# First raw Bass version of the fused DLRM tower: embedding gathers, pairwise interactions and a three-layer MLP, pipelined over two slots per block with hand-placed semaphores

A Trainium2 kernel in raw Bass, reviewed for correctness before it was run.

## The reference

~~~python
import numpy as np
import jax
import jax.numpy as jnp
def _softmax(x, axis=-1):
    return jax.nn.softmax(x, axis=axis)
def _gelu(x):
    return jax.nn.gelu(x, approximate=True)
def _silu(x):
    return jax.nn.silu(x)
def _sigmoid(x):
    return jax.nn.sigmoid(x)
def _layernorm(x, axis=-1, eps=1e-05):
    m = jnp.mean(x, axis=axis, keepdims=True)
    v = jnp.var(x, axis=axis, keepdims=True)
    return (x - m) / jnp.sqrt(v + eps)
def _scatter_add(tgt, idx, src, axis=0):
    return tgt.at[idx].add(src)
def _segment_sum(src, seg, n):
    return jax.ops.segment_sum(src, seg, n)
kernel_name = 'mk_dlrm_tower_d1_rec_r8_507c0c'
def setup_inputs(seed: int=0):
    np.random.seed(seed)
    _w = jnp.asarray
    def _rec_inputs():
        import jax
        import jax.numpy as jnp
        _tk = jax.random.key(seed)
        ids = jnp.stack([jax.random.randint(jax.random.fold_in(_tk, 200 + f), (2048,), 0, v, jnp.int32) for f, v in enumerate([1000, 1250, 125000, 1250, 1000, 1250, 12500, 1250, 12500, 12500, 12500, 12500, 1000, 1250, 12500, 1250, 1250, 1000, 1000, 12500, 12500, 1000, 1250, 1250, 1250, 1000])], axis=1)
        tbl_0 = 0.05 * jax.random.normal(jax.random.fold_in(_tk, 500 + 0), (1000, 128), jnp.float32)
        tbl_1 = 0.05 * jax.random.normal(jax.random.fold_in(_tk, 500 + 1), (1250, 128), jnp.float32)
        tbl_2 = 0.05 * jax.random.normal(jax.random.fold_in(_tk, 500 + 2), (125000, 128), jnp.float32)
        tbl_3 = 0.05 * jax.random.normal(jax.random.fold_in(_tk, 500 + 3), (1250, 128), jnp.float32)
        tbl_4 = 0.05 * jax.random.normal(jax.random.fold_in(_tk, 500 + 4), (1000, 128), jnp.float32)
        tbl_5 = 0.05 * jax.random.normal(jax.random.fold_in(_tk, 500 + 5), (1250, 128), jnp.float32)
        tbl_6 = 0.05 * jax.random.normal(jax.random.fold_in(_tk, 500 + 6), (12500, 128), jnp.float32)
        tbl_7 = 0.05 * jax.random.normal(jax.random.fold_in(_tk, 500 + 7), (1250, 128), jnp.float32)
        tbl_8 = 0.05 * jax.random.normal(jax.random.fold_in(_tk, 500 + 8), (12500, 128), jnp.float32)
        tbl_9 = 0.05 * jax.random.normal(jax.random.fold_in(_tk, 500 + 9), (12500, 128), jnp.float32)
        tbl_10 = 0.05 * jax.random.normal(jax.random.fold_in(_tk, 500 + 10), (12500, 128), jnp.float32)
        tbl_11 = 0.05 * jax.random.normal(jax.random.fold_in(_tk, 500 + 11), (12500, 128), jnp.float32)
        tbl_12 = 0.05 * jax.random.normal(jax.random.fold_in(_tk, 500 + 12), (1000, 128), jnp.float32)
        tbl_13 = 0.05 * jax.random.normal(jax.random.fold_in(_tk, 500 + 13), (1250, 128), jnp.float32)
        tbl_14 = 0.05 * jax.random.normal(jax.random.fold_in(_tk, 500 + 14), (12500, 128), jnp.float32)
        tbl_15 = 0.05 * jax.random.normal(jax.random.fold_in(_tk, 500 + 15), (1250, 128), jnp.float32)
        tbl_16 = 0.05 * jax.random.normal(jax.random.fold_in(_tk, 500 + 16), (1250, 128), jnp.float32)
        tbl_17 = 0.05 * jax.random.normal(jax.random.fold_in(_tk, 500 + 17), (1000, 128), jnp.float32)
        tbl_18 = 0.05 * jax.random.normal(jax.random.fold_in(_tk, 500 + 18), (1000, 128), jnp.float32)
        tbl_19 = 0.05 * jax.random.normal(jax.random.fold_in(_tk, 500 + 19), (12500, 128), jnp.float32)
        tbl_20 = 0.05 * jax.random.normal(jax.random.fold_in(_tk, 500 + 20), (12500, 128), jnp.float32)
        tbl_21 = 0.05 * jax.random.normal(jax.random.fold_in(_tk, 500 + 21), (1000, 128), jnp.float32)
        tbl_22 = 0.05 * jax.random.normal(jax.random.fold_in(_tk, 500 + 22), (1250, 128), jnp.float32)
        tbl_23 = 0.05 * jax.random.normal(jax.random.fold_in(_tk, 500 + 23), (1250, 128), jnp.float32)
        tbl_24 = 0.05 * jax.random.normal(jax.random.fold_in(_tk, 500 + 24), (1250, 128), jnp.float32)
        tbl_25 = 0.05 * jax.random.normal(jax.random.fold_in(_tk, 500 + 25), (1000, 128), jnp.float32)
        _rk = jax.random.fold_in(_tk, 7)
        r_dense_x = -0.000514642 + 1.00011 * jax.random.normal(jax.random.fold_in(_rk, 101), (2048, 128), jnp.float32)
        W_top1 = 0.0456912 * jax.random.normal(jax.random.fold_in(_tk, 801), (479, 512), jnp.float32)
        W_top2 = 0.0441942 * jax.random.normal(jax.random.fold_in(_tk, 802), (512, 256), jnp.float32)
        W_top3 = 0.0625 * jax.random.normal(jax.random.fold_in(_tk, 803), (256, 1), jnp.float32)
        b_top1 = jnp.zeros((512,), jnp.float32)
        b_top2 = jnp.zeros((256,), jnp.float32)
        return (r_dense_x, ids, tbl_0, tbl_1, tbl_2, tbl_3, tbl_4, tbl_5, tbl_6, tbl_7, tbl_8, tbl_9, tbl_10, tbl_11, tbl_12, tbl_13, tbl_14, tbl_15, tbl_16, tbl_17, tbl_18, tbl_19, tbl_20, tbl_21, tbl_22, tbl_23, tbl_24, tbl_25, W_top1, b_top1, W_top2, b_top2, W_top3)
    r_dense_x, ids, tbl_0, tbl_1, tbl_2, tbl_3, tbl_4, tbl_5, tbl_6, tbl_7, tbl_8, tbl_9, tbl_10, tbl_11, tbl_12, tbl_13, tbl_14, tbl_15, tbl_16, tbl_17, tbl_18, tbl_19, tbl_20, tbl_21, tbl_22, tbl_23, tbl_24, tbl_25, W_top1, b_top1, W_top2, b_top2, W_top3 = _rec_inputs()
    def _L0_rec_setup():
        import jax, jax.numpy as jnp
        import numpy as np
        F = 26
        D = 128
        B = 2048
        _TRIU_I, _TRIU_J = np.triu_indices(F + 1, k=1)
        _TRIU_I = jnp.asarray(_TRIU_I)
        _TRIU_J = jnp.asarray(_TRIU_J)
        key = jax.random.key(seed)
        k1, k2 = jax.random.split(key)
        sparse_x = jax.random.normal(k1, (B, F, D), dtype=jnp.float32)
        dense_x = jax.random.normal(k2, (B, D), dtype=jnp.float32)
        return {'sparse_x': sparse_x, 'dense_x': dense_x}
    _L0_rec_all = _L0_rec_setup()
    _L0_rec_in = {k: v for k, v in _L0_rec_all.items() if k in ()}
    del _L0_rec_all
    return {'r_dense_x': r_dense_x, 'ids': ids, 'tbl_0': tbl_0, 'tbl_1': tbl_1, 'tbl_2': tbl_2, 'tbl_3': tbl_3, 'tbl_4': tbl_4, 'tbl_5': tbl_5, 'tbl_6': tbl_6, 'tbl_7': tbl_7, 'tbl_8': tbl_8, 'tbl_9': tbl_9, 'tbl_10': tbl_10, 'tbl_11': tbl_11, 'tbl_12': tbl_12, 'tbl_13': tbl_13, 'tbl_14': tbl_14, 'tbl_15': tbl_15, 'tbl_16': tbl_16, 'tbl_17': tbl_17, 'tbl_18': tbl_18, 'tbl_19': tbl_19, 'tbl_20': tbl_20, 'tbl_21': tbl_21, 'tbl_22': tbl_22, 'tbl_23': tbl_23, 'tbl_24': tbl_24, 'tbl_25': tbl_25, 'W_top1': W_top1, 'b_top1': b_top1, 'W_top2': W_top2, 'b_top2': b_top2, 'W_top3': W_top3}
def reference(r_dense_x, ids, tbl_0, tbl_1, tbl_2, tbl_3, tbl_4, tbl_5, tbl_6, tbl_7, tbl_8, tbl_9, tbl_10, tbl_11, tbl_12, tbl_13, tbl_14, tbl_15, tbl_16, tbl_17, tbl_18, tbl_19, tbl_20, tbl_21, tbl_22, tbl_23, tbl_24, tbl_25, W_top1, b_top1, W_top2, b_top2, W_top3):
    import jax
    import jax.numpy as jnp
    def _L0_rec_ref(sparse_x, dense_x):
        import jax, jax.numpy as jnp
        import numpy as np
        F = 26
        D = 128
        B = 2048
        _TRIU_I, _TRIU_J = np.triu_indices(F + 1, k=1)
        _TRIU_I = jnp.asarray(_TRIU_I)
        _TRIU_J = jnp.asarray(_TRIU_J)
        combined = jnp.concatenate([sparse_x, dense_x[:, None, :]], axis=1)
        interact = jnp.einsum('bfd,bgd->bfg', combined, combined)
        return interact[:, _TRIU_I, _TRIU_J]
    e = jnp.stack([tbl_0[ids[:, 0]], tbl_1[ids[:, 1]], tbl_2[ids[:, 2]], tbl_3[ids[:, 3]], tbl_4[ids[:, 4]], tbl_5[ids[:, 5]], tbl_6[ids[:, 6]], tbl_7[ids[:, 7]], tbl_8[ids[:, 8]], tbl_9[ids[:, 9]], tbl_10[ids[:, 10]], tbl_11[ids[:, 11]], tbl_12[ids[:, 12]], tbl_13[ids[:, 13]], tbl_14[ids[:, 14]], tbl_15[ids[:, 15]], tbl_16[ids[:, 16]], tbl_17[ids[:, 17]], tbl_18[ids[:, 18]], tbl_19[ids[:, 19]], tbl_20[ids[:, 20]], tbl_21[ids[:, 21]], tbl_22[ids[:, 22]], tbl_23[ids[:, 23]], tbl_24[ids[:, 24]], tbl_25[ids[:, 25]]], axis=1)
    z = _L0_rec_ref(e, r_dense_x)
    z = z.reshape(z.shape[0], -1)
    h = jnp.concatenate([z, r_dense_x], axis=1)
    h = jnp.maximum(h @ W_top1 + b_top1, 0.0)
    h = jnp.maximum(h @ W_top2 + b_top2, 0.0)
    y = h @ W_top3
    return y
_drawn_inputs = setup_inputs
def setup_inputs(seed=0):
    import zlib
    import numpy as np
    out = dict(_drawn_inputs(seed))
    spreads = {'b_top1': (0.0, 0.1), 'b_top2': (0.0, 0.1)}
    factors = {}
    for name, (base, spread) in spreads.items():
        noise = np.random.default_rng([zlib.crc32(name.encode()), seed]).standard_normal(out[name].shape)
        drawn = base * np.exp(spread * noise) if base else spread * noise
        out[name] = jnp.asarray(drawn.astype(out[name].dtype))
    for name, factor in factors.items():
        out[name] = (out[name] * factor).astype(out[name].dtype)
    return out
~~~

## The kernel

A first version; none has passed the check yet.

The kernel gathers 26 embedding rows per sample, adds the dense row, transposes each feature on TensorE and forms all pairwise dot products with one small matmul per sample. VectorE lays the products out as `z` with the pair index on partitions, so that the first MLP layer is eight accumulating matmuls against a re-laid `w1`. Two 128-sample slots make a block, and on TensorE the MLP of block i-1 runs between the transposes and the interactions of slot 0 of block i. All eight PSUM banks are used: two for transposes, four for interactions and two for the MLP.

~~~python
from contextlib import ExitStack
import concourse.bass as bass
from concourse import mybir
F32 = mybir.dt.float32
I32 = mybir.dt.int32
ALU = mybir.AluOpType
ACT = mybir.ActivationFunctionType
P = 128
ROWS = (1000, 1250, 125000, 1250, 1000, 1250, 12500, 1250, 12500, 12500, 12500, 12500, 1000,
        1250, 12500, 1250, 1250, 1000, 1000, 12500, 12500, 1000, 1250, 1250, 1250, 1000)
NF = len(ROWS)
FS = NF + 2
PER_BANK = 4
NGROUP = (NF + PER_BANK) // PER_BANK
NQ = 4
QUAD = P // NQ
GW = (NF + NQ - 1) // NQ
NSLOT = 2
H1, H2 = 512, 256
NH1, NH2 = H1 // P, H2 // P
def pair_rows():
    rows = [[-1] * GW for _ in range(P)]
    n = 0
    for f in range(NF + 1):
        for g in range(f + 1, NF + 1):
            q, j = divmod(g - 1, GW)
            rows[32 * q + f][j] = n
            n += 1
    return rows, n
def build(nc, ids, tables, dense, w1, b1, w2, b2, w3, ident, limit, out):
    batch = dense.shape[0]
    ntile = batch // P
    nblock = ntile // NSLOT
    BLK = NSLOT * P
    NSTEP = GW + 1
    with ExitStack() as ctx:
        def sb(name, shape, dt=F32):
            return ctx.enter_context(nc.sbuf_tensor(name, shape, dt))
        def psum(name, shape):
            return ctx.enter_context(nc.psum_tensor(name, shape, F32))
        def sem(name):
            return ctx.enter_context(nc.semaphore(name))
        ids_raw = sb("ids_raw", [P, ntile, NF], I32)
        ids_neg = sb("ids_neg", [P, ntile, NF], I32)
        ids_ok = sb("ids_ok", [P, ntile, NF], I32)
        lim = sb("lim", [P, NF], I32)
        idx = [sb(f"idx{s}", [P, NF], I32) for s in range(NSLOT)]
        emb = [sb(f"emb{s}", [P, NF + 1, P]) for s in range(NSLOT)]
        embT = [sb(f"embT{s}", [P, P, FS]) for s in range(NSLOT)]
        z = sb("z", [P, NSTEP, BLK])
        w1_sb = sb("w1_sb", [P, NSTEP, H1])
        w2_sb = sb("w2_sb", [P, NH1, H2])
        w3_sb = sb("w3_sb", [P, NH2])
        b1_sb = sb("b1_sb", [P, NH1])
        b2_sb = sb("b2_sb", [P, NH2])
        ident_sb = sb("ident_sb", [P, P])
        h1 = sb("h1", [P, NH1, BLK])
        h2 = sb("h2", [P, NH2, BLK])
        y = sb("y", [1, batch])
        tp = [psum(f"tp{k}", [P, PER_BANK, P]) for k in range(2)]
        zp = [psum(f"zp{s}", [P, QUAD, 32]) for s in range(NSLOT)]
        hp = [psum(f"hp{k}", [P, 2, BLK]) for k in range(2)]
        ids_in = sem("ids_in")
        weights_in = sem("weights_in")
        ident_in = sem("ident_in")
        clamp = sem("clamp")
        z_zero = sem("z_zero")
        idx_ready = [sem(f"idx_ready{s}") for s in range(NSLOT)]
        gathered = [[sem(f"gathered{s}_{g}") for g in range(NGROUP)] for s in range(NSLOT)]
        dense_in = [sem(f"dense_in{s}") for s in range(NSLOT)]
        transposed = [sem(f"transposed{s}") for s in range(NSLOT)]
        tp_full = [sem(f"tp_full{k}") for k in range(2)]
        tp_free = [sem(f"tp_free{k}") for k in range(2)]
        interacted = [sem(f"interacted{s}") for s in range(NSLOT)]
        z_ready = [sem(f"z_ready{s}") for s in range(NSLOT)]
        h1_full = sem("h1_full")
        h1_ready = sem("h1_ready")
        h2_full = sem("h2_full")
        h2_ready = sem("h2_ready")
        y_full = sem("y_full")
        y_ready = sem("y_ready")
        stored = sem("stored")
        def members(g):
            return range(PER_BANK * g, min(PER_BANK * (g + 1), NF + 1))
        def copies_before(s, g):
            return sum((NGROUP * s + g) % 2 == n % 2 for n in range(NGROUP * s + g))
        def copies_per_block(k):
            return sum(n % 2 == k for n in range(NGROUP * NSLOT))
        dense_v = dense.rearrange("(t p) d -> t p d", p=P)
        block = ctx.enter_context(nc.Block())
        @block.sync
        def _(sp):
            sp.dma_start(ids_raw[:], ids).then_inc(ids_in, 16)
            sp.dma_start(lim[:], limit).then_inc(ids_in, 16)
            sp.dma_start(w1_sb[:], w1).then_inc(weights_in, 16)
            with nc.sync.Fori(0, nblock) as i:
                for s in range(NSLOT):
                    sp.wait_ge(transposed[s], i)
                    sp.dma_start(emb[s][:, NF, :], dense_v[i * NSLOT + s, :, :]
                                 ).then_inc(dense_in[s], 16)
            sp.wait_ge(y_ready, nblock)
            sp.dma_start(out.rearrange("b o -> o b"), y[:]).then_inc(stored, 16)
            sp.wait_ge(stored, 16)
        @block.gpsimd
        def _(pool):
            with nc.gpsimd.Fori(0, nblock) as i:
                for s in range(NSLOT):
                    pool.wait_ge(ids_in, 32)
                    pool.wait_ge(idx_ready[s], i + 1)
                    pool.wait_ge(transposed[s], i)
                    for f in range(NF):
                        nc.gpsimd.indirect_dma_start(
                            emb[s][:, f, :], None, tables[f],
                            bass.IndirectOffsetOnAxis(idx[s][:, f:f + 1], 0),
                        ).then_inc(gathered[s][f // PER_BANK], 16)
        @block.scalar
        def _(act):
            act.dma_start(ident_sb[:], ident).then_inc(ident_in, 16)
            act.dma_start(w2_sb[:], w2).then_inc(weights_in, 16)
            act.dma_start(w3_sb[:], w3).then_inc(weights_in, 16)
            act.dma_start(b1_sb[:], b1).then_inc(weights_in, 16)
            act.dma_start(b2_sb[:], b2).then_inc(weights_in, 16)
            def copy_tile(s, i):
                act.wait_ge(z_ready[s], i)
                for g in range(NGROUP):
                    k = (NGROUP * s + g) % 2
                    m = members(g)
                    act.wait_ge(tp_full[k], i * copies_per_block(k) + (copies_before(s, g) + 1))
                    nc.scalar.copy(embT[s][:, :, m[0]:m[-1] + 1].rearrange("d b f -> d f b"),
                                   tp[k][:, 0:len(m), :]).then_inc(tp_free[k], 1)
            def mlp(j):
                for m in range(NH1):
                    act.wait_ge(h1_full, j * NH1 + (m + 1))
                    nc.scalar.activation(h1[:, m, :], hp[m % 2][:, m // 2, :], ACT.Relu,
                                         bias=b1_sb[:, m:m + 1]).then_inc(h1_ready, 1)
                for n in range(NH2):
                    act.wait_ge(h2_full, j * NH2 + (n + 1))
                    nc.scalar.activation(h2[:, n, :], hp[n % 2][:, 0, :], ACT.Relu,
                                         bias=b2_sb[:, n:n + 1]).then_inc(h2_ready, 1)
                act.wait_ge(y_full, j + 1)
                nc.scalar.copy(y[:, bass.ds(j * BLK, BLK)], hp[0][0:1, 1, :]).then_inc(y_ready, 1)
            copy_tile(0, 0)
            act.wait_ge(weights_in, 80)
            copy_tile(1, 0)
            with nc.scalar.Fori(1, nblock) as i:
                copy_tile(0, i)
                mlp(i - 1)
                copy_tile(1, i)
            mlp(nblock - 1)
        @block.vector
        def _(dve):
            dve.wait_ge(ids_in, 32)
            lim_b = lim[:, None, :].broadcast_to([P, ntile, NF])
            nc.vector.tensor_scalar(ids_neg[:], ids_raw[:], 0, None, ALU.is_lt).then_inc(clamp, 1)
            dve.wait_ge(clamp, 1)
            nc.vector.tensor_tensor(ids_neg[:], ids_neg[:], lim_b, ALU.mult).then_inc(clamp, 1)
            dve.wait_ge(clamp, 2)
            nc.vector.tensor_tensor(ids_ok[:], ids_raw[:], ids_neg[:], ALU.add).then_inc(clamp, 1)
            nc.vector.tensor_scalar(lim[:], lim[:], 1, None, ALU.subtract).then_inc(clamp, 1)
            dve.wait_ge(clamp, 4)
            nc.vector.tensor_tensor(ids_ok[:], ids_ok[:], lim_b, ALU.min).then_inc(clamp, 1)
            dve.wait_ge(clamp, 5)
            nc.vector.tensor_scalar(ids_ok[:], ids_ok[:], 0, None, ALU.max).then_inc(clamp, 1)
            dve.wait_ge(clamp, 6)
            nc.vector.memset(z[:], 0.0).then_inc(z_zero, 1)
            dve.wait_ge(z_zero, 1)
            with nc.vector.Fori(0, nblock) as i:
                for s in range(NSLOT):
                    dve.wait_ge(transposed[s], i)
                    nc.vector.tensor_copy(idx[s][:], ids_ok[:, bass.ds(i * NSLOT + s, 1), :]
                                          ).then_inc(idx_ready[s], 1)
                for s in range(NSLOT):
                    dve.wait_ge(interacted[s], i + 1)
                    for c in range(NQ):
                        for q in range(NQ):
                            w = min(GW, NF - GW * q)
                            nc.vector.tensor_copy(
                                z[32 * q:32 * q + NF, 0:w, P * s + QUAD * c:P * s + QUAD * (c + 1)],
                                zp[s][32 * c:32 * c + NF, :, GW * q:GW * q + w].rearrange("f u g -> f g u"))
                    nc.vector.tensor_copy(z[:, GW, P * s:P * (s + 1)], embT[s][:, :, NF]
                                          ).then_inc(z_ready[s], 1)
        @block.tensor
        def _(pe):
            def transpose_tile(s, i):
                for g in range(NGROUP):
                    k = (NGROUP * s + g) % 2
                    m = members(g)
                    n = sum(f < NF for f in m)
                    pe.wait_ge(gathered[s][g], i * (16 * n) + 16 * n)
                    if m[-1] == NF:
                        pe.wait_ge(dense_in[s], i * 16 + 16)
                    pe.wait_ge(tp_free[k], i * copies_per_block(k) + copies_before(s, g))
                    for f in m:
                        last = nc.tensor.transpose(tp[k][:, f - m[0], :], emb[s][:, f, :], ident_sb[:])
                    last.then_inc(tp_full[k], 1)
            def interact_tile(s, i, after=None):
                for k in range(2):
                    done = copies_before(s, NGROUP - 1 - ((NGROUP * (s + 1) - 1) % 2 != k)) + 1
                    pe.wait_ge(tp_free[k], i * copies_per_block(k) + done)
                pe.wait_ge(z_ready[s], i)
                for u in range(QUAD):
                    for c in range(NQ):
                        b = QUAD * c + u
                        last = nc.tensor.matmul(zp[s][32 * c:32 * c + NF, u, 0:NF],
                                                embT[s][:, b, 0:NF], embT[s][:, b, 1:NF + 1],
                                                start=True, stop=True)
                        if after is not None and u == c == 0:
                            last.then_inc(transposed[after], 1)
                last.then_inc(interacted[s], 1)
            def mlp(j, after=None):
                for s in range(NSLOT):
                    pe.wait_ge(z_ready[s], j + 1)
                for m in range(NH1):
                    if m == 2:
                        pe.wait_ge(y_ready, j)
                    for k in range(NSTEP):
                        last = nc.tensor.matmul(hp[m % 2][:, m // 2, :], w1_sb[:, k, P * m:P * (m + 1)],
                                                z[:, k, :], start=(k == 0), stop=(k == NSTEP - 1))
                        if after is not None and m == k == 0:
                            last.then_inc(transposed[after], 1)
                    last.then_inc(h1_full, 1)
                for n in range(NH2):
                    for m in range(NH1):
                        if n == 0:
                            pe.wait_ge(h1_ready, j * NH1 + (m + 1))
                        last = nc.tensor.matmul(hp[n % 2][:, 0, :], w2_sb[:, m, P * n:P * (n + 1)],
                                                h1[:, m, :], start=(m == 0), stop=(m == NH1 - 1))
                    last.then_inc(h2_full, 1)
                for n in range(NH2):
                    pe.wait_ge(h2_ready, j * NH2 + (n + 1))
                    last = nc.tensor.matmul(hp[0][0:1, 1, :], w3_sb[:, n:n + 1], h2[:, n, :],
                                            start=(n == 0), stop=(n == NH2 - 1))
                last.then_inc(y_full, 1)
            pe.wait_ge(ident_in, 16)
            transpose_tile(0, 0)
            interact_tile(0, 0, after=0)
            transpose_tile(1, 0)
            interact_tile(1, 0, after=1)
            pe.wait_ge(weights_in, 80)
            with nc.tensor.Fori(1, nblock) as i:
                transpose_tile(0, i)
                mlp(i - 1, after=0)
                interact_tile(0, i)
                transpose_tile(1, i)
                interact_tile(1, i, after=1)
            mlp(nblock - 1)
def kernel(**inputs):
    import numpy as np
    import concourse.bacc as bacc
    from concourse.bass_utils import run_bass_kernel_spmd
    ids = np.asarray(inputs["ids"])
    batch = ids.shape[0]
    w1 = np.asarray(inputs["W_top1"])
    rows, npair = pair_rows()
    w1_laid = np.zeros((P, GW + 1, H1), w1.dtype)
    for p in range(P):
        for j in range(GW):
            if rows[p][j] >= 0:
                w1_laid[p, j] = w1[rows[p][j]]
    w1_laid[:, GW] = w1[npair:]
    arrays = {
        "ids": np.ascontiguousarray(ids.reshape(batch // P, P, NF).transpose(1, 0, 2)),
        "dense": np.ascontiguousarray(inputs["r_dense_x"]),
        "w1": w1_laid,
        "b1": np.ascontiguousarray(np.asarray(inputs["b_top1"]).reshape(NH1, P).T),
        "w2": np.ascontiguousarray(np.asarray(inputs["W_top2"]).reshape(NH1, P, H2).transpose(1, 0, 2)),
        "b2": np.ascontiguousarray(np.asarray(inputs["b_top2"]).reshape(NH2, P).T),
        "w3": np.ascontiguousarray(np.asarray(inputs["W_top3"]).reshape(NH2, P).T),
        "ident": np.eye(P, dtype=np.float32),
        "limit": np.ascontiguousarray(np.broadcast_to(np.array(ROWS, np.int32), (P, NF))),
    }
    for f in range(NF):
        arrays[f"tbl_{f}"] = np.ascontiguousarray(inputs[f"tbl_{f}"])
    nc = bacc.Bacc("TRN2", target_bir_lowering=False, num_devices=1)
    ap = {name: nc.dram_tensor(name, a.shape, mybir.dt.from_np(a.dtype), kind="ExternalInput").ap()
          for name, a in arrays.items()}
    out = nc.dram_tensor("out", (batch, 1), F32, kind="ExternalOutput").ap()
    build(nc, ap["ids"], [ap[f"tbl_{f}"] for f in range(NF)], ap["dense"], ap["w1"], ap["b1"],
          ap["w2"], ap["b2"], ap["w3"], ap["ident"], ap["limit"], out)
    r = run_bass_kernel_spmd(nc, [arrays], core_ids=[0])
    return r.results[0]["out"]
~~~

## The check

The check is the build for the chip, then a run in the instruction-level simulator with its race detector on. The run must end, and the outputs must be finite and agree with the reference within bounds. The ways it can end:

A. it passes
B. a data race: two accesses to the same memory (SBUF, PSUM or DRAM) that nothing orders, a PSUM bank conflict among them
C. a semaphore race: a wait that different increments can meet, or an increment or clear that is not ordered with a wait and can change what the wait sees
D. deadlock or hang: instructions wait on each other for ever, whether the build finds the cycle, the simulator stops, or the run times out
E. NaN or inf turns up in an output or on the way
F. wrong values: finite, but they differ from the reference by more than the check allows
G. a read of memory that was never written or still holds another tile's data, or an access out of bounds
H. the build refuses the kernel: no space, an operand or instruction that the hardware rules do not allow, or a check of the builder such as low-precision accumulation
I. the chip stops the program with an error

## The review, before the run

**Space.** SBUF comes to roughly 106 KB per partition. PSUM is `tp` 2×2 KiB, `zp` 2×4 KiB and `hp` 2×2 KiB, which is exactly eight aligned banks.

**Layout.** `pair_rows` sends (f, g) to partition 32q+f, step j, with g-1 = 7q+j. The z copies use widths 7, 7, 7, 5, which match. Unused rows carry zero weights, and those never written are zero from the memset. There are 351 pairs, so `w1[npair:]` is 128 rows. Safe.

**Gathers.** `emb[s]` and `idx[s]` are rewritten only after `transposed[s] >= i`. That semaphore rises on the first matmul after the transposes, and PE completes in order. It totals 8: one in the prelude and one per trip for i=1..7. `gathered` gains 64 per trip (32 for group 6), matching `16 * n`. Safe.

**tp.** There are seven uses per bank per block. `interact_tile` waits for 7i+4 and 7i+3 in slot 0, and for 7i+7 on both banks in slot 1, which matches the parity of groups 0..13. Safe.

**embT and zp.** ACT waits `z_ready[s] >= i`. This follows DVE's last read of both buffers, and DVE itself waited on `interacted`. PE waits on the same semaphore before writing `zp`. Safe.

**z.** DVE rewrites slot s after `interacted[s] >= i+1`, which PE issues after `mlp(i-1)`. Safe.

**Clamp chain, weights, identity.** Each dependent DVE step waits on `clamp`. `weights_in` totals 5×16 = 80. Safe.

**Deadlock.** DVE copies both index tiles of trip i before waiting for `interacted`. From DVE, PE's mlp(i-1) needs only the `z_ready` of trip i-1. ACT's order (copy 0, mlp, copy 1) matches PE's. No cycle found.

**hp, the place that deserves the least trust.** Each `hp[k]` is one bank with two halves, and the waits protect halves:
- PE writes m=0 to `hp[0]` half 0, m=1 to `hp[1]` half 0, m=2 to `hp[0]` half 1 and m=3 to `hp[1]` half 1.
- ACT reads each result after `h1_full`.
- Before m=2 the only wait is `pe.wait_ge(y_ready, j)`, which covers the previous block's y. Nothing makes PE wait for `h1_ready >= 4j+1`, so its write to `hp[0]` half 1 is unordered with ACT's read of half 0.
- m=3 against ACT's read of m=1 has the same gap in `hp[1]`.
- Layer two, n=0, starts in `hp[0]` half 0 after only `h1_ready >= 4j+1`, while ACT may still be reading m=2 from half 1.

The bytes are disjoint. The Trainium skill's PSUM page says that a TensorE write and a ScalarE read in one bank and quadrant collide even at disjoint columns, and asks for semaphores by bank and quadrant. Both accesses here span all 128 partitions.

Timing probably keeps them apart: m=1 is eight matmuls, while the activation reads 256 columns. No semaphore guarantees it, and a detector that works from ordering would report it in the first `mlp`. The needed wait is `h1_ready >= j*NH1 + m-1` for m ≥ 2, plus `h1_ready >= j*NH1 + 3` before n=0.

Elsewhere `hp` is ordered. The y matmul waits on `h2_ready`. The next block's m=0 follows ACT's y copy through the `tp_free` waits of slot 1.

**Builder risks.** `tensor_copy(idx[s][:], ids_ok[:, bass.ds(...), :])` pairs [128,26] with [128,1,26]. The interaction matmuls write at start partition 96, which the TensorE page lists as a legal column position. Either could be refused, but neither seems likely.

**Numerics.** Everything but the ids and their limits is fp32. PSUM groups in one bank never interleave, and each opens with `start`. Ids stay below 2^24, so the fp32 clamp arithmetic is exact.

A 0.23, B 0.58, C 0.02, D 0.02, E 0.01, F 0.02, G 0.02, H 0.09, I 0.01

Forecast: B

## The result

The version failed with a data race.

~~~text
PsumBankConflict: PSUM bank conflict (core 0): Activation READ(hp0) and the earlier PE WRITE(hp0) both use PSUM bank 6, partitions 0-31, and nothing orders them: the earlier instruction is PE instruction #355 and engine Activation is only synchronized with PE instructions through #345. Two engines may not access one 2048-byte PSUM bank within the same 32-partition quadrant at the same time, reads included and whether or not their bytes overlap (here partitions 0-127 on PE and 0-127 on Activation): the bank is one single-ported RAM per partition and the hardware does not arbitrate. On trn2 the NEFF runs to completion and NRT reports TRAINIUM_NC_ERROR_TYPE_PSUM_COLLISION (NRT_EXEC_COMPLETED_WITH_ERR, code 1004), a colliding read can return corrupted data and a colliding Activation or DVE write is mostly dropped; measured for every pairing of a PE write, an Activation read or write and a DVE read or write in one block, clean across quadrants and across banks. Order the two with a semaphore wait, or put them on different banks. (neuron-cc's scheduler fences such pairs, in a pass concourse does not run; Tile serializes the accesses to each PSUM bank.)
Prior Instruction I-917 :  PE Matmult out=[dt.float32@hp0_set+256:[[512, 128], [1, 256]]] in=[dt.float32@z_set+256:[[2048, 128], [1, 256]], dt.float32@w1_sb_set+768:[[4096, 128], [1, 128]]] start_tensor_calc=False stop_tensor_calc=False tile_size=(128, 128) tile_position=(0, 0) 
Current Instruction I-329 : ACT Activation wait:S[h1_full]>=R[Activation_tmp_326] out=[dt.float32@h1_set:[[1024, 128], [1, 256]]] in=[dt.float32@hp0_set:[[512, 128], [1, 256]], dt.float32@b1_sb_set:[[4, 128], [1, 1]], 1, 0] func=ActivationFunctionType.Relu  update:S[h1_ready]++1
~~~

## The repair

A later version passed the same check. Against the failing version:

~~~diff
--- before.py
+++ after.py
@@ -59,7 +59,7 @@
         y = sb("y", [1, batch])
         tp = [psum(f"tp{k}", [P, PER_BANK, P]) for k in range(2)]
         zp = [psum(f"zp{s}", [P, QUAD, 32]) for s in range(NSLOT)]
-        hp = [psum(f"hp{k}", [P, 2, BLK]) for k in range(2)]
+        hp = [psum(f"hp{k}", [P, 512]) for k in range(2)]
         ids_in = sem("ids_in")
         weights_in = sem("weights_in")
         ident_in = sem("ident_in")
@@ -103,11 +103,10 @@
             sp.wait_ge(stored, 16)
         @block.gpsimd
         def _(pool):
-            with nc.gpsimd.Fori(0, nblock) as i:
+            with nc.gpsimd.Fori(1, nblock + 1) as turn:
                 for s in range(NSLOT):
                     pool.wait_ge(ids_in, 32)
-                    pool.wait_ge(idx_ready[s], i + 1)
-                    pool.wait_ge(transposed[s], i)
+                    pool.wait_ge(idx_ready[s], turn)
                     for f in range(NF):
                         nc.gpsimd.indirect_dma_start(
                             emb[s][:, f, :], None, tables[f],
@@ -131,14 +130,14 @@
             def mlp(j):
                 for m in range(NH1):
                     act.wait_ge(h1_full, j * NH1 + (m + 1))
-                    nc.scalar.activation(h1[:, m, :], hp[m % 2][:, m // 2, :], ACT.Relu,
+                    nc.scalar.activation(h1[:, m, :], hp[m % 2][:, 0:BLK], ACT.Relu,
                                          bias=b1_sb[:, m:m + 1]).then_inc(h1_ready, 1)
                 for n in range(NH2):
                     act.wait_ge(h2_full, j * NH2 + (n + 1))
-                    nc.scalar.activation(h2[:, n, :], hp[n % 2][:, 0, :], ACT.Relu,
+                    nc.scalar.activation(h2[:, n, :], hp[n % 2][:, 0:BLK], ACT.Relu,
                                          bias=b2_sb[:, n:n + 1]).then_inc(h2_ready, 1)
                 act.wait_ge(y_full, j + 1)
-                nc.scalar.copy(y[:, bass.ds(j * BLK, BLK)], hp[0][0:1, 1, :]).then_inc(y_ready, 1)
+                nc.scalar.copy(y[:, bass.ds(j * BLK, BLK)], hp[0][0:1, 0:BLK]).then_inc(y_ready, 1)
             copy_tile(0, 0)
             act.wait_ge(weights_in, 80)
             copy_tile(1, 0)
@@ -211,10 +210,12 @@
                 for s in range(NSLOT):
                     pe.wait_ge(z_ready[s], j + 1)
                 for m in range(NH1):
-                    if m == 2:
+                    if m == 0:
                         pe.wait_ge(y_ready, j)
+                    if m >= 2:
+                        pe.wait_ge(h1_ready, j * NH1 + (m - 1))
                     for k in range(NSTEP):
-                        last = nc.tensor.matmul(hp[m % 2][:, m // 2, :], w1_sb[:, k, P * m:P * (m + 1)],
+                        last = nc.tensor.matmul(hp[m % 2][:, 0:BLK], w1_sb[:, k, P * m:P * (m + 1)],
                                                 z[:, k, :], start=(k == 0), stop=(k == NSTEP - 1))
                         if after is not None and m == k == 0:
                             last.then_inc(transposed[after], 1)
@@ -222,13 +223,13 @@
                 for n in range(NH2):
                     for m in range(NH1):
                         if n == 0:
-                            pe.wait_ge(h1_ready, j * NH1 + (m + 1))
-                        last = nc.tensor.matmul(hp[n % 2][:, 0, :], w2_sb[:, m, P * n:P * (n + 1)],
+                            pe.wait_ge(h1_ready, j * NH1 + max(m + 1, NH1 - 1))
+                        last = nc.tensor.matmul(hp[n % 2][:, 0:BLK], w2_sb[:, m, P * n:P * (n + 1)],
                                                 h1[:, m, :], start=(m == 0), stop=(m == NH1 - 1))
                     last.then_inc(h2_full, 1)
                 for n in range(NH2):
                     pe.wait_ge(h2_ready, j * NH2 + (n + 1))
-                    last = nc.tensor.matmul(hp[0][0:1, 1, :], w3_sb[:, n:n + 1], h2[:, n, :],
+                    last = nc.tensor.matmul(hp[0][0:1, 0:BLK], w3_sb[:, n:n + 1], h2[:, n, :],
                                             start=(n == 0), stop=(n == NH2 - 1))
                 last.then_inc(y_full, 1)
             pe.wait_ge(ident_in, 16)
~~~

## Which parts matter

Each of these was run through the same check:

- the repair without its part at lines 106 to 110 (from `with nc.gpsimd.Fori(0, nblock) as i:`) of the failing version: passed the check
- only the part of the repair at lines 62 to 62 (from `hp = [psum(f"hp{k}", [P, 2, BLK]) for k in range(2)]`) of the failing version: was refused by the build ("IndexError: too many indices for AP: access pattern is 2-dimensional, but 3 were indexed /   line 278, in kernel: build(nc, ap["ids"], [ap[f"tbl_{f}"] for f in range(NF)], ap["dense"], ap["w1"], ap["b1"], /   line 116, in build: @block.scalar")
- only the part of the repair at lines 134 to 134 (from `nc.scalar.activation(h1[:, m, :], hp[m % 2][:, m // 2, :], ACT.Relu,`) of the failing version: was refused by the build ("IndexError: slice (Some(0), Some(256), None) for dimension 1 is out of range [0, 2] for [128, 2, 256] /   line 278, in kernel: build(nc, ap["ids"], [ap[f"tbl_{f}"] for f in range(NF)], ap["dense"], ap["w1"], ap["b1"], /   line 116, in build: @block.scalar")
- only the part of the repair at lines 138 to 141 (from `nc.scalar.activation(h2[:, n, :], hp[n % 2][:, 0, :], ACT.Relu,`) of the failing version: was refused by the build ("IndexError: slice (Some(0), Some(256), None) for dimension 1 is out of range [0, 2] for [128, 2, 256] /   line 278, in kernel: build(nc, ap["ids"], [ap[f"tbl_{f}"] for f in range(NF)], ap["dense"], ap["w1"], ap["b1"], /   line 116, in build: @block.scalar")
- only the part of the repair at lines 214 to 217 (from `if m == 2:`) of the failing version: was refused by the build ("IndexError: slice (Some(0), Some(256), None) for dimension 1 is out of range [0, 2] for [128, 2, 256] /   line 280, in kernel: build(nc, ap["ids"], [ap[f"tbl_{f}"] for f in range(NF)], ap["dense"], ap["w1"], ap["b1"], /   line 182, in build: @block.tensor")
- only the part of the repair at lines 225 to 231 (from `pe.wait_ge(h1_ready, j * NH1 + (m + 1))`) of the failing version: was refused by the build ("IndexError: slice (Some(0), Some(256), None) for dimension 1 is out of range [0, 2] for [128, 2, 256] /   line 278, in kernel: build(nc, ap["ids"], [ap[f"tbl_{f}"] for f in range(NF)], ap["dense"], ap["w1"], ap["b1"], /   line 182, in build: @block.tensor")

## Why

**The fault.** Each `hp[k]` is declared `[P, 2, BLK]`: two halves of 256 fp32 values, together one 2 KiB bank. Layer one writes `hp[m % 2][:, m // 2, :]`, so m=0 and m=2 share the bank of `hp[0]`, and m=1 and m=3 share that of `hp[1]`. ScalarE reads each result with `nc.scalar.activation(h1[:, m, :], hp[m % 2][:, m // 2, :], ACT.Relu,`. Before m=2 the tensor engine waits only on `pe.wait_ge(y_ready, j)`. That counts the y copies of earlier blocks and is a wait for 0 when j=0. Its first wait on `h1_ready` comes in layer two, so the m=2 and m=3 matmuls are unordered with the m=0 and m=1 activations.

**Reading the message.** The earlier instruction has `z_set+256`, which is k=1. It has `w1_sb_set+768` = 512·1 + 128·2, so m=2. Its output `hp0_set+256` is the second half. The later activation reads `hp0_set` from its start and writes `h1_set` from its start, so it is m=0.

Numbering PE's transposes and matmuls from 1, the prelude has 2·27 + 2·128 = 310. `transpose_tile(0, i)` of trip i=1 ends at 337, and m=0 of `mlp(0)` is 338–345. Then m=1 is 346–353, and m=2 has k=0 at 354 and k=1 at 355. The message says Activation is synchronized through #345, which is the last m=0 matmul that `h1_full` announces, and conflicts with #355. This is the first `mlp`.

ScalarE can lag here. PE's group 6 needs only the copies of groups 0, 2 and 4 on its bank. When PE enters `mlp`, the copies of groups 5 and 6 may still lie ahead of ScalarE's first activation.

**What the repair does.** `if m >= 2: pe.wait_ge(h1_ready, j * NH1 + (m - 1))` holds m=2 until activation m=0 is done, and m=3 until m=1 is done. `max(m + 1, NH1 - 1)` holds layer two's first write to `hp[0]` until three activations are done, m=2 among them. These order every layer-one reuse of a bank, so they cure the fault.

The change to `[P, 512]` with `0:BLK` everywhere makes the results share bytes as well as the bank. By itself it orders nothing: without the waits, m=2 could overwrite m=0 unread. The `[P, 2, BLK]` layout with only the new `h1_ready` waits should suffice by the same reasoning (not run).

Moving `y_ready` to m=0 suits the new layout, where y and m=0 share bytes. The slot-1 `tp_free` waits already place ScalarE's y copy before the next block's m=0.

**What has nothing to do with it.** The GpSimd loop change is not needed: the repair without it passed. The dropped `transposed` wait was already implied, because DVE waits on `transposed[s]` before it raises `idx_ready[s]`.

**Not settled.** Each of the other parts run alone was refused with an IndexError, because declaration and indexing no longer matched. Those runs show that none of these parts builds alone, not which wait is necessary. The m=3 and layer-two gaps are found by reading; the message names one conflict.

## On a chip

Yes, whenever the two accesses overlap in time: the Trainium skill's PSUM page reports that a TensorE write and a ScalarE read on one bank and quadrant raise `PSUM_COLLISION` even at disjoint columns, with status 1004, and that colliding readers mostly get wrong data. Whether they overlap in this kernel on a chip is not shown; the code has no wait that prevents it.

## The review in hindsight

The review named the cause and chose the right letter. The deciding step was to check `hp` by bank instead of by half: "Nothing makes PE wait for `h1_ready >= 4j+1`, so its write to `hp[0]` half 1 is unordered with ACT's read of half 0." That is the pair and the `mlp` in the message, and the waits it asked for are, in value, those of the repair.

One remark was weak: "Timing probably keeps them apart: m=1 is eight matmuls, while the activation reads 256 columns." It assumed that ScalarE is free when `h1_full` rises. In ScalarE's loop `copy_tile(0, i)` stands before `mlp(i - 1)`, and PE's `tp_free` waits let it enter `mlp` with up to two of those copies outstanding. The message lists the m=0 activation after a matmul of m=2, without showing what delayed it. The review did not let the remark decide, so the forecast was unaffected.

## What to carry to other kernels

When two results share a PSUM bank as separate halves, check the order of engines per bank and 32-partition quadrant, not per byte range. For every TensorE write, find the wait that covers the last ScalarE and the last VectorE access, read or write, to anything in that bank, earlier results of the same layer included. A wait on an older block's semaphore count does not cover the current block's reads, and an estimate of timing is no substitute, since the reading engine may have other work queued first.
